# A change to a kernel

A Trainium2 kernel in Tile for eight cores. Each change is traced through the code before it is run; then its result is given, and at the end why.

## The inputs

From the reference program:

~~~python
kernel_name = 'mk_seq_postln_d1_jaxref_r8_d86d16'
_drawn_inputs = setup_float32
def setup_float32(seed: int=0):
    np.random.seed(seed)
    _w = jnp.asarray
    def _L0_attn_setup():
        import jax, jax.numpy as jnp
        import numpy as np
        B, S, D_IN, D_H = (8, 512, 128, 128)
        def _uniform(k, shape, bound):
            return jax.random.uniform(k, shape, jnp.float32, -bound, bound)
        def log_g(v):
            return jnp.where(v >= 0, jnp.log(jnp.where(v >= 0, v + 0.5, 1.0)), -jax.nn.softplus(-v))
        key = jax.random.key(0)
        ks = jax.random.split(key, 5)
        stdv = 1.0 / np.sqrt(D_IN)
        x = jax.random.normal(ks[0], (B, S, D_IN), jnp.float32)
        Wz = _uniform(ks[1], (D_H, D_IN), stdv)
        bz = _uniform(ks[2], (D_H,), stdv)
        Wh = _uniform(ks[3], (D_H, D_IN), stdv)
        bh = _uniform(ks[4], (D_H,), stdv)
        return {'x': x, 'Wz': Wz, 'bz': bz, 'Wh': Wh, 'bh': bh}
    _L0_attn_in = _L0_attn_setup()
    def _L0_ffn_setup():
        import jax, jax.numpy as jnp
        import numpy as np
        B, T, E, C, H, G = (2, 256, 8, 128, 256, 16)
        key = jax.random.key(0)
        ks = jax.random.split(key, 7)
        return {'hidden_states': jax.random.normal(ks[0], (B, T, C), jnp.float32), 'w_red': jax.random.normal(ks[1], (C, G), jnp.float32) * 0.02, 'wg': jax.random.normal(ks[2], (E, G), jnp.float32), 'W1': jax.random.normal(ks[3], (E, C, H), jnp.float32) * 0.02, 'b1': jax.random.normal(ks[4], (E, H), jnp.float32) * 0.02, 'W2': jax.random.normal(ks[5], (E, H, C), jnp.float32) * 0.02, 'b2': jax.random.normal(ks[6], (E, C), jnp.float32) * 0.02}
    _L0_ffn_in = _L0_ffn_setup()
    _d = {'L0_attn_x': _L0_attn_in['x'], 'L0_attn_Wz': _L0_attn_in['Wz'], 'L0_attn_bz': _L0_attn_in['bz'], 'L0_attn_Wh': _L0_attn_in['Wh'], 'L0_attn_bh': _L0_attn_in['bh'], 'L0_ffn_w_red': _L0_ffn_in['w_red'], 'L0_ffn_wg': _L0_ffn_in['wg'], 'L0_ffn_W1': _L0_ffn_in['W1'], 'L0_ffn_b1': _L0_ffn_in['b1'], 'L0_ffn_W2': _L0_ffn_in['W2'], 'L0_ffn_b2': _L0_ffn_in['b2']}
    _x0 = _d['L0_attn_x']
    _d['L0_attn_x'] = jax.random.normal(jax.random.fold_in(jax.random.key(0), 1), (8, 512, 128), dtype=_x0.dtype)
    del _x0
    return _d
def setup_float32(seed=0):
    import zlib
    import numpy as np
    out = dict(_drawn_inputs(seed))
    spreads = {}
    factors = {'L0_attn_bz': 8.0,
     'L0_ffn_w_red': 8.0,
     'L0_ffn_wg': 8.0,
     'L0_ffn_W1': 8.0,
     'L0_ffn_b1': 8.0,
     'L0_ffn_W2': 8.0,
     'L0_ffn_b2': 8.0}
    for name, (base, spread) in spreads.items():
        noise = np.random.default_rng([zlib.crc32(name.encode()), seed]).standard_normal(out[name].shape)
        drawn = base * np.exp(spread * noise) if base else spread * noise
        out[name] = jnp.asarray(drawn.astype(out[name].dtype))
    for name, factor in factors.items():
        out[name] = (out[name] * factor).astype(out[name].dtype)
    return out
def setup_inputs():
    return {k: jnp.asarray(v).astype(jnp.bfloat16) for k, v in setup_float32(0).items()}
~~~

## The kernel

This version passes the check below.

~~~python
from concourse import mybir
F32 = mybir.dt.float32
BF16 = mybir.dt.bfloat16
U32 = mybir.dt.uint32
ALU = mybir.AluOpType
ACTF = mybir.ActivationFunctionType
AX = mybir.AxisListType
EPS = 1e-5
BIG = 1e30
def input_shard_spec():
    return {"L0_attn_x": (("core_a", "core_b", "hbm"), None, None)}
def kernel(tc, ins, outs):
    nc = tc.nc
    V, A, G, P = nc.vector, nc.scalar, nc.gpsimd, nc.tensor
    x = ins["L0_attn_x"]
    Wz, bz, Wh, bh = (ins["L0_attn_" + k] for k in ("Wz", "bz", "Wh", "bh"))
    w_red, wg, W1, b1, W2, b2 = (
        ins["L0_ffn_" + k] for k in ("w_red", "wg", "W1", "b1", "W2", "b2")
    )
    out = outs[0]
    with (
        tc.sbuf_pool(name="sb", bufs=1) as sb,
        tc.psum_pool(name="ps", bufs=1) as ps,
        tc.manual_schedule(),
    ):
        def bank(tag, shape, dt, name):
            return ps.tile(shape, dt, name=name, tag=tag, bufs=1)
        xin = sb.tile([128, 2, 2, 128], BF16, name="xin")
        xr = x[0, :, :].rearrange("(h p j) c -> h p j c", h=2, j=2)
        wzh = sb.tile([128, 2, 128], BF16, name="wzh")
        bias = sb.tile([128, 2], BF16, name="bias")
        wred = sb.tile([128, 16], BF16, name="wred")
        wgs = sb.tile([8, 16], BF16, name="wgs")
        w1 = sb.tile([128, 8, 128, 2], BF16, name="w1")
        w2 = sb.tile([128, 8, 2, 128], BF16, name="w2")
        def load(o, i):
            nc.sync.dma_start(out=o, in_=i)
        load(xin[:, 0], xr[0])
        load(wzh[:, 1], Wh[:, :])
        load(wzh[:, 0], Wz[:, :])
        load(bias[:, 1:2], bh[:].rearrange("(p o) -> p o", o=1))
        load(bias[:, 0:1], bz[:].rearrange("(p o) -> p o", o=1))
        load(xin[:, 1], xr[1])
        def const(eng, shape, dt, val, name):
            t = sb.tile(shape, dt, name=name)
            eng.memset(t[:], val)
            return t
        def diag(src, fill, name):
            t = sb.tile([128, 128], BF16, name=name)
            G.affine_select(out=t[:], in_=src[:], compare_op=ALU.is_equal, fill=fill, base=0,
                            pattern=[[-1, 128]], channel_multiplier=1)
            return t
        warm = const(V, [128, 1], F32, 0.0, "warm")
        dz = const(V, [128, 512], BF16, 0.0, "dz")
        A.activation(warm[:], warm[:], ACTF.Sigmoid)
        nb = const(G, [8, 4], F32, -BIG, "nb")
        for o in (0, 4):
            G.affine_select(out=nb[:], in_=nb[:], compare_op=ALU.not_equal, fill=0.0, base=-o,
                            pattern=[[-1, 4]], channel_multiplier=1)
        G.dma_start(out=wgs[:], in_=wg[:, :])
        G.dma_start(out=wred[:], in_=w_red[:, :])
        one = const(G, [128, 128], BF16, 1.0, "one")
        ident = diag(one, 0.0, "ident")
        mhalf = const(G, [128, 2], F32, -0.5, "mhalf")
        iota40 = const(G, [128, 40], F32, -1.0, "iota40")
        for o in (0, 32):
            G.iota(iota40[:, o : o + 8], pattern=[[1, 8]], base=0, channel_multiplier=0,
                   allow_small_or_imprecise_dtypes=True)
        b1a = const(V, [128, 4, 128, 2], BF16, 0.0, "b1a")
        identf = sb.tile([8, 8], F32, name="identf")
        A.copy(b1a[0:8].rearrange("e p q k -> e p (q k)"), nb[:, :, None].to_broadcast([8, 4, 256]))
        b2a = const(V, [128, 2, 128], BF16, 0.0, "b2a")
        four = const(V, [128, 128], BF16, 4.0, "four")
        ident4 = diag(four, 0.0, "ident4")
        identb = diag(four, 1e9, "identb")
        V.tensor_copy(identf[:], ident[0:8, 0:8])
        cb = sb.tile([128, 128], BF16, name="cb")
        V.tensor_scalar(cb[:], ident[:], -1.0 / 128, None, ALU.add)
        cf = sb.tile([128, 136], F32, name="cf")
        V.tensor_copy(cf[:, 0:128], cb[:])
        onehot = const(V, [128, 4, 128], BF16, 0.0, "onehot")
        epsb = const(V, [128, 1], F32, (EPS / 128.0) ** 0.5, "epsb")
        load(w1[:].rearrange("c e q k -> c e (q k)"), W1[:, :, :].rearrange("e c h -> c e h"))
        load(b1a[32:40].rearrange("e p q k -> e p (q k)"), b1[:, None, :].to_broadcast([8, 4, 256]))
        load(b2a[32:40], b2[:, None, :].to_broadcast([8, 2, 128]))
        load(
            w2[:].rearrange("q e k c -> q e (k c)"),
            W2[:, :, :].rearrange("e (q k) c -> q e (k c)", k=2),
        )
        xT = sb.tile([128, 2, 128, 2], BF16, name="xT")
        xTf = sb.tile([128, 2, 128, 2], F32, name="xTf")
        H = sb.tile([128, 2, 128, 2], F32, name="H")
        bsc = sb.tile([128, 4], F32, name="bsc")
        wT = sb.tile([128, 2, 128], BF16, name="wT")
        gate = [{}, {}]
        ndum = [0]
        def copy(eng, o, i):
            (A.copy if eng is A else V.tensor_copy)(o, i)
        def dummy(tag, n, cols=128):
            if n == 0:
                return
            ndum[0] += 1
            pd = bank(tag, [128, 512], F32, f"pd{ndum[0]}")
            for _ in range(n):
                P.matmul(pd[:, 0:cols], lhsT=dz[:, 0:128], rhs=dz[:, 0:cols], start=True, stop=True)
        def xpose(h):
            px = bank(f"b{h}", [128, 2, 128], BF16, f"px{h}")
            for j in range(2):
                P.transpose(px[:, j], xin[:, h, j], ident[:])
            copy((V, A)[h], xT[:, h], px[:].rearrange("d j p -> d p j"))
        def proj(h, which=((1, "p"), (0, "z"))):
            rhs = xT[:, h].rearrange("d p j -> d (p j)")
            for i, name in which:
                tag = ("p10", "p11", "b2", "b3")[2 * h + 1 - i]
                kp = bank(tag, [128, 256], F32, f"kp{h}{name}")
                gate[h][name] = kp
                P.matmul(kp[:], lhsT=wT[:, i], rhs=rhs, start=True, stop=True)
        def gates_act(h):
            kp, kz = gate[h]["p"], gate[h]["z"]
            for n in ("sg", "zs", "a", "g", "b"):
                gate[h][n] = sb.tile([128, 256], F32, name=f"{n}{h}")
            A.activation(gate[h]["sg"][:], kp[:], ACTF.Sigmoid, bias=bsc[:, 1:2])
            A.activation(gate[h]["zs"][:], kz[:], ACTF.Sigmoid, bias=bsc[:, 0:1])
            A.activation(gate[h]["a"][:], kz[:], ACTF.Sigmoid, bias=bsc[:, 2:3], scale=-1.0)
        def gates_dve(h):
            g = gate[h]
            V.scalar_tensor_tensor(g["g"][:], g["p"][:], bsc[:, 3:4], g["sg"][:], ALU.add, ALU.max)
            V.tensor_tensor(g["b"][:], g["g"][:], g["zs"][:], ALU.mult)
        def scan(h):
            init = 0.5 if h == 0 else H[:, 0, 127, 1:2]
            V.tensor_tensor_scan(
                H[:, h].rearrange("d p j -> d (p j)"), gate[h]["a"][:], gate[h]["b"][:],
                init, ALU.mult, ALU.add,
            )
        every = [sb.tile([128, 8, 256], BF16, name=f"every{h}") for h in range(2)]
        ots = [sb.tile([128, 256], BF16, name=f"ot{h}") for h in range(2)]
        S = [{}, {}]
        def T(h, name, shape, dt=F32):
            t = sb.tile(shape, dt, name=f"{name}_{h}")
            S[h][name] = t
            return t
        def yx(h):
            if h == 0:
                S[h]["psy"] = [bank(t, [128, 136], F32, f"psy0{t}")[:] for t in ("b0", "p11")]
            else:
                t = bank("b1", [128, 2, 136], F32, "psy1")
                S[h]["psy"] = [t[:, 0], t[:, 1]]
            for j in range(2):
                y = S[h]["psy"][j]
                P.matmul(y, lhsT=xTf[:, h, :, j], rhs=cf[:], start=True, stop=False)
                if h == 1:
                    yh(h, j)
        def yh(h, j):
            P.matmul(S[h]["psy"][j], lhsT=H[:, h, :, j], rhs=cf[:], start=False, stop=True)
        def logits(h):
            lg = T(h, "lg", [128, 2, 8])
            for j in range(2):
                V.tensor_copy(lg[:, j], S[h]["psy"][j][:, 128:136])
        def squares(h):
            psy = S[h]["psy"]
            ssq = T(h, "ssq", [128, 2])
            junk = T(h, "junk", [128, 2, 128])
            rstd = T(h, "rstd", [128, 2])
            for j in range(2):
                A.activation(junk[:, j], psy[j][:, 0:128], ACTF.Square, scale=128.0 ** -0.5, bias=epsb[:],
                             accum_out=ssq[:, j : j + 1])
                G.tensor_tensor(rstd[:, j : j + 1], ssq[:, j : j + 1], mhalf[:, 0:1], ALU.pow)
        def argmax(h):
            lg = S[h]["lg"]
            mx = T(h, "mx", [128, 2, 8])
            ix = T(h, "ix", [128, 2, 8], U32)
            D = T(h, "D", [128, 2, 2, 128], BF16)
            for j in range(2):
                V.max(mx[:, j], lg[:, j])
            for j in range(2):
                V.max_index(ix[:, j], mx[:, j], lg[:, j])
            for j in range(2):
                V.tensor_scalar(D[:, j, 0], ident4[:], ix[:, j, 0:1], None, ALU.is_gt)
                V.tensor_scalar(D[:, j, 1], identb[:], ix[:, j, 0:1], None, ALU.is_le)
        def hot(h):
            ix = S[h]["ix"]
            for j in range(2):
                V.tensor_scalar(onehot[:, 2 * h + j, 0:40], iota40[:], ix[:, j, 0:1], None, ALU.is_equal)
        def ohT(h, eng):
            pso = bank(("p11", "b3")[h], [128, 2, 128], F32, f"pso{h}")
            oh = T(h, "oh", [128, 256], BF16)
            for j in range(2):
                P.matmul(pso[:, j], lhsT=onehot[:, 2 * h + j], rhs=ident[:], start=True, stop=True)
            copy(eng, oh[:], pso[:].rearrange("e j t -> e (j t)"))
        def x1mul(h):
            psy, rstd = S[h]["psy"], S[h]["rstd"]
            x1 = T(h, "x1", [128, 2, 128], BF16)
            for j in range(2):
                if h == 0:
                    A.activation(x1[:, j], psy[j][:, 0:128], ACTF.Copy, scale=rstd[:, j : j + 1])
                else:
                    V.tensor_scalar(x1[:, j], psy[j][:, 0:128], rstd[:, j : j + 1], None, ALU.mult)
        def xmask(h):
            x1, D = S[h]["x1"], S[h]["D"]
            xm = T(h, "xm", [128, 2, 256], BF16)
            if h == 0:
                px = [bank(t, [128, 2, 128], F32, f"psx{t}")[:] for t in ("b2", "b3")]
            else:
                t = bank("b3", [128, 2, 2, 128], F32, "psx1")
                px = [t[:, 0], t[:, 1]]
            for j in range(2):
                P.matmul(px[j], lhsT=x1[:, j], rhs=D[:, j].rearrange("t s u -> t (s u)"),
                         start=True, stop=True)
            for j in range(2):
                copy((V, A)[j] if h == 0 else V, xm[:, :, j * 128 : (j + 1) * 128], px[j])
        def score_a(h):
            lg, rstd, mx = (S[h][k] for k in ("lg", "rstd", "mx"))
            nh = T(h, "nh", [128, 2])
            bi = T(h, "bi", [128, 2])
            th = T(h, "th", [128, 2, 8])
            G.tensor_scalar(nh[:], rstd[:], -0.5, None, ALU.mult)
            G.tensor_tensor(bi[:], mx[:, :, 0], nh[:], ALU.mult)
            G.tensor_scalar(bi[:], bi[:], -1.0, None, ALU.mult)
            for j in range(2):
                A.activation(th[:, j], lg[:, j], ACTF.Tanh,
                             bias=bi[:, j : j + 1], scale=nh[:, j : j + 1])
        def score_b(h):
            th, ix = S[h]["th"], S[h]["ix"]
            sr = T(h, "sr", [128, 2])
            m = T(h, "m", [128, 2, 2])
            w = T(h, "w", [128, 2, 2])
            V.tensor_scalar(th[:], th[:], 1.0, None, ALU.add)
            V.tensor_scalar(m[:, :, 0], ix[:, :, 0], 4.0, None, ALU.is_lt)
            V.reciprocal(th[:], th[:])
            V.tensor_scalar(m[:, :, 1], ix[:, :, 0], 4.0, None, ALU.is_ge)
            V.tensor_reduce(sr[:], th[:], AX.X, ALU.add)
            V.tensor_scalar(sr[:], sr[:], 2.0, -8.0, ALU.mult, ALU.add)
            V.reciprocal(sr[:], sr[:])
            V.tensor_tensor(w[:], m[:], sr[:, :, None].to_broadcast([128, 2, 2]), ALU.mult)
        def l1(h, q):
            oh, xm = S[h]["oh"], S[h]["xm"]
            gh = S[h].get("gh") or T(h, "gh", [128, 8, 256], BF16)
            p1 = bank(f"p1{q}", [128, 4, 256], F32, f"p1_{h}{q}")
            for i in range(4):
                p, k = 2 * q + i // 2, i % 2
                P.matmul(p1[:, i], lhsT=w1[:, p, :, k], rhs=xm[:, 0], start=True, stop=False)
                P.matmul(p1[:, i], lhsT=w1[:, 4 + p, :, k], rhs=xm[:, 1], start=False, stop=False)
                P.matmul(p1[:, i], lhsT=b1a[:, p, :, k], rhs=oh[:], start=False, stop=True)
            A.activation(
                gh[:, 4 * q : 4 * q + 4].rearrange("a i t -> a (i t)"),
                p1[:].rearrange("a i t -> a (i t)"), ACTF.Gelu,
            )
        def l2(h, j, lo, hi):
            oh, gh = S[h]["oh"], S[h]["gh"]
            js = slice(j * 128, (j + 1) * 128)
            if lo == 0:
                p2 = bank(f"b{h + 2 * j}", [128, 2, 128], F32, f"p2_{h}{j}")
                S[h]["p2", j] = p2
                P.matmul(p2[:], lhsT=oh[:, js], rhs=b2a[:], start=True, stop=False)
            p2 = S[h]["p2", j]
            for i in range(lo, hi):
                p, k = i // 2, i % 2
                P.matmul(p2[:], lhsT=gh[:, i, js], rhs=w2[:, p::4, k, :], start=False, stop=(i == 7))
        def ln2(h, j):
            w, x1 = S[h]["w"], S[h]["x1"]
            if j == 0:
                T(h, "z", [128, 2, 128])
                T(h, "mv", [128, 2, 2])
                T(h, "st", [128, 2, 6])
                T(h, "r2", [128, 2])
            z, mv, st, r2, p2 = (S[h][k] for k in ("z", "mv", "st", "r2", ("p2", j)))
            js = slice(j * 128, (j + 1) * 128)
            V.scalar_tensor_tensor(z[:, j], p2[:, 0], w[:, j, 0:1], x1[:, j], ALU.mult, ALU.add)
            V.scalar_tensor_tensor(z[:, j], p2[:, 1], w[:, j, 1:2], z[:, j], ALU.mult, ALU.add)
            V.bn_stats(st[:, j], z[:, j])
            V.bn_aggr(mv[:, j], st[:, j])
            V.tensor_scalar(r2[:, j : j + 1], mv[:, j, 1:2], EPS, None, ALU.add)
            G.tensor_tensor(r2[:, j : j + 1], r2[:, j : j + 1], mhalf[:, 0:1], ALU.pow)
        def norm2(h, j):
            z, mv, r2 = (S[h][k] for k in ("z", "mv", "r2"))
            V.tensor_scalar(ots[h][:, j * 128 : (j + 1) * 128], z[:, j], mv[:, j, 0:1],
                            r2[:, j : j + 1], ALU.subtract, ALU.mult)
        def wtrans(i, tag, eng):
            pw = bank(tag, [128, 128], BF16, f"pw{i}")
            P.transpose(pw[:], wzh[:, i], ident[:])
            copy(eng, wT[:, i], pw[:])
        dummy("p10", 3, 512)
        dummy("p10", 2)
        xpose(0)
        dummy("p10", 3)
        wtrans(1, "b2", V)
        sq = sb.tile([8, 16], F32, name="wgsq")
        ssq = sb.tile([8, 1], F32, name="wgssq")
        wgn = sb.tile([8, 16], F32, name="wgn")
        wrT = sb.tile([16, 128], F32, name="wrT")
        wgT = sb.tile([16, 8], F32, name="wgT")
        A.activation(sq[:], wgs[:], ACTF.Square, accum_out=ssq[:])
        G.tensor_scalar(ssq[:], ssq[:], 1e-8, None, ALU.max)
        G.tensor_tensor(ssq[:], ssq[:], mhalf[0:8, 0:1], ALU.pow)
        pr = bank("b1", [16, 128], F32, "pr")
        P.matmul(pr[:], lhsT=wred[:], rhs=cb[:], start=True, stop=True)
        dummy("p10", 2)
        wtrans(0, "b3", A)
        V.tensor_copy(bsc[:, 1:2], bias[:, 1:2])
        V.tensor_scalar(bsc[:, 3:4], bias[:, 1:2], 0.5, None, ALU.add)
        V.tensor_copy(wrT[:], pr[:])
        V.tensor_scalar(wgn[:], wgs[:], ssq[:, 0:1], None, ALU.mult)
        pg = bank("b0", [16, 8], F32, "pg")
        P.transpose(pg[:], wgn[:], identf[:])
        proj(0, ((1, "p"),))
        V.tensor_copy(wgT[:], pg[:])
        V.tensor_copy(bsc[:, 0:1], bias[:, 0:1])
        V.tensor_scalar(bsc[:, 2:3], bias[:, 0:1], -1.0, None, ALU.mult)
        dummy("b0", 2)
        proj(0, ((0, "z"),))
        pwr = bank("b0", [128, 8], F32, "pwr")
        P.matmul(pwr[:], lhsT=wrT[:], rhs=wgT[:], start=True, stop=True)
        V.tensor_copy(cf[:, 128:136], pwr[:])
        G.tensor_copy(xTf[:, 0], xT[:, 0])
        gates_act(0)
        xpose(1)
        yx(0)
        dummy("b1", 6)
        proj(1)
        gates_dve(0)
        scan(0)
        G.tensor_copy(xTf[:, 1], xT[:, 1])
        gates_act(1)
        dummy("b1", 8)
        yh(0, 0)
        yh(0, 1)
        gates_dve(1)
        logits(0)
        squares(0)
        argmax(0)
        dummy("b1", 24)
        x1mul(0)
        hot(0)
        xmask(0)
        ohT(0, A)
        scan(1)
        score_a(0)
        A.activation(warm[:], warm[:], ACTF.Gelu)
        l1(0, 0)
        yx(1)
        logits(1)
        squares(1)
        argmax(1)
        hot(1)
        l1(0, 1)
        ohT(1, V)
        x1mul(1)
        xmask(1)
        score_b(0)
        score_a(1)
        score_b(1)
        l2(0, 0, 0, 4)
        l2(0, 1, 0, 4)
        l1(1, 0)
        l2(0, 0, 4, 8)
        l2(0, 1, 4, 8)
        l1(1, 1)
        outr = out[:, :, :].rearrange("r (h p j) c -> h p r (j c)", h=2, j=2)
        with tc.collective(
            replica_groups=[list(range(8))], shared_outs=[every[0][:], every[1][:]], sems=2
        ) as cc:
            def send(h):
                cc.remote_dma_broadcast_einops(
                    every[h][:], ots[h][:], remote_sem=cc.sems[h], repeat="R p f -> S p R f"
                )
                cc.wait_inc(cc.sems[h], 16, acquire=[every[h][:]])
                nc.sync.dma_start(out=outr[h], in_=every[h][:])
            ln2(0, 0)
            ln2(0, 1)
            norm2(0, 0)
            norm2(0, 1)
            send(0)
            l2(1, 0, 0, 4)
            l2(1, 1, 0, 4)
            l2(1, 0, 4, 8)
            l2(1, 1, 4, 8)
            ln2(1, 0)
            ln2(1, 1)
            norm2(1, 0)
            norm2(1, 1)
            send(1)
~~~

## The check

Each version is built for the chip and then run in the instruction-level simulator with its race detector on. The run must end, and the outputs must be finite and agree with the reference within bounds. A version can fail by a data race, a semaphore race, a deadlock, NaN or inf, wrong values, a read of memory that it has not written, or a refusal by the build. The simulator fills memory that was never written with NaN and refuses most reads of bytes that still belong to an earlier tile. Tile gives a tile its slot at its first write; tiles of one tag take their slots in the order in which the code first writes them, while other ready work may be reordered; a deadlock over slots is found when the kernel is built.

## Change 1, to the kernel above

~~~diff
--- before.py
+++ after.py
@@ -53,33 +53,28 @@
         warm = const(V, [128, 1], F32, 0.0, "warm")
         dz = const(V, [128, 512], BF16, 0.0, "dz")
         A.activation(warm[:], warm[:], ACTF.Sigmoid)
-        nb = const(G, [8, 4], F32, -BIG, "nb")
-        for o in (0, 4):
-            G.affine_select(out=nb[:], in_=nb[:], compare_op=ALU.not_equal, fill=0.0, base=-o,
-                            pattern=[[-1, 4]], channel_multiplier=1)
+        one = const(G, [128, 128], BF16, 1.0, "one")
+        ident = diag(one, 0.0, "ident")
         G.dma_start(out=wgs[:], in_=wg[:, :])
         G.dma_start(out=wred[:], in_=w_red[:, :])
-        one = const(G, [128, 128], BF16, 1.0, "one")
-        ident = diag(one, 0.0, "ident")
         mhalf = const(G, [128, 2], F32, -0.5, "mhalf")
-        iota40 = const(G, [128, 40], F32, -1.0, "iota40")
-        for o in (0, 32):
-            G.iota(iota40[:, o : o + 8], pattern=[[1, 8]], base=0, channel_multiplier=0,
-                   allow_small_or_imprecise_dtypes=True)
-        b1a = const(V, [128, 4, 128, 2], BF16, 0.0, "b1a")
         identf = sb.tile([8, 8], F32, name="identf")
-        A.copy(b1a[0:8].rearrange("e p q k -> e p (q k)"), nb[:, :, None].to_broadcast([8, 4, 256]))
-        b2a = const(V, [128, 2, 128], BF16, 0.0, "b2a")
-        four = const(V, [128, 128], BF16, 4.0, "four")
-        ident4 = diag(four, 0.0, "ident4")
-        identb = diag(four, 1e9, "identb")
         V.tensor_copy(identf[:], ident[0:8, 0:8])
         cb = sb.tile([128, 128], BF16, name="cb")
         V.tensor_scalar(cb[:], ident[:], -1.0 / 128, None, ALU.add)
         cf = sb.tile([128, 136], F32, name="cf")
         V.tensor_copy(cf[:, 0:128], cb[:])
+        big = const(V, [8, 16], F32, 1e4, "big")
+        b1a = const(V, [128, 4, 128, 2], BF16, 0.0, "b1a")
+        nb = const(G, [8, 4], F32, -BIG, "nb")
+        for o in (0, 4):
+            G.affine_select(out=nb[:], in_=nb[:], compare_op=ALU.not_equal, fill=0.0, base=-o,
+                            pattern=[[-1, 4]], channel_multiplier=1)
+        b2a = const(V, [128, 2, 128], BF16, 0.0, "b2a")
+        four = const(V, [128, 128], BF16, 4.0, "four")
         onehot = const(V, [128, 4, 128], BF16, 0.0, "onehot")
         epsb = const(V, [128, 1], F32, (EPS / 128.0) ** 0.5, "epsb")
+        iota40 = sb.tile([128, 40], F32, name="iota40")
         load(w1[:].rearrange("c e q k -> c e (q k)"), W1[:, :, :].rearrange("e c h -> c e h"))
         load(b1a[32:40].rearrange("e p q k -> e p (q k)"), b1[:, None, :].to_broadcast([8, 4, 256]))
         load(b2a[32:40], b2[:, None, :].to_broadcast([8, 2, 128]))
@@ -161,19 +156,31 @@
             ssq = T(h, "ssq", [128, 2])
             junk = T(h, "junk", [128, 2, 128])
             rstd = T(h, "rstd", [128, 2])
-            for j in range(2):
-                A.activation(junk[:, j], psy[j][:, 0:128], ACTF.Square, scale=128.0 ** -0.5, bias=epsb[:],
-                             accum_out=ssq[:, j : j + 1])
-                G.tensor_tensor(rstd[:, j : j + 1], ssq[:, j : j + 1], mhalf[:, 0:1], ALU.pow)
+            if h == 0:
+                for j in range(2):
+                    A.activation(junk[:, j], psy[j][:, 0:128], ACTF.Square, scale=128.0 ** -0.5,
+                                 bias=epsb[:], accum_out=ssq[:, j : j + 1])
+                    G.tensor_tensor(rstd[:, j : j + 1], ssq[:, j : j + 1], mhalf[:, 0:1], ALU.pow)
+            else:
+                bst = T(h, "bst", [128, 2, 6])
+                bmv = T(h, "bmv", [128, 2, 2])
+                for j in range(2):
+                    V.bn_stats(bst[:, j], psy[j][:, 0:128])
+                for j in range(2):
+                    V.bn_aggr(bmv[:, j], bst[:, j])
+                V.tensor_scalar(ssq[:], bmv[:, :, 1], EPS, None, ALU.add)
+                G.tensor_tensor(rstd[:], ssq[:], mhalf[:], ALU.pow)
         def argmax(h):
             lg = S[h]["lg"]
             mx = T(h, "mx", [128, 2, 8])
             ix = T(h, "ix", [128, 2, 8], U32)
+            for j in range(2):
+                V.max(mx[:, j], lg[:, j])
+            for j in range(2):
+                V.max_index(ix[:, j], mx[:, j], lg[:, j])
+        def masks(h):
+            ix = S[h]["ix"]
             D = T(h, "D", [128, 2, 2, 128], BF16)
-            for j in range(2):
-                V.max(mx[:, j], lg[:, j])
-            for j in range(2):
-                V.max_index(ix[:, j], mx[:, j], lg[:, j])
             for j in range(2):
                 V.tensor_scalar(D[:, j, 0], ident4[:], ix[:, j, 0:1], None, ALU.is_gt)
                 V.tensor_scalar(D[:, j, 1], identb[:], ix[:, j, 0:1], None, ALU.is_le)
@@ -282,44 +289,51 @@
         dummy("p10", 3, 512)
         dummy("p10", 2)
         xpose(0)
-        dummy("p10", 3)
-        wtrans(1, "b2", V)
+        dummy("p10", 2)
+        wtrans(1, "b2", A)
+        dummy("p10", 2)
+        proj(0, ((1, "p"),))
+        wtrans(0, "b3", V)
         sq = sb.tile([8, 16], F32, name="wgsq")
         ssq = sb.tile([8, 1], F32, name="wgssq")
         wgn = sb.tile([8, 16], F32, name="wgn")
         wrT = sb.tile([16, 128], F32, name="wrT")
         wgT = sb.tile([16, 8], F32, name="wgT")
         A.activation(sq[:], wgs[:], ACTF.Square, accum_out=ssq[:])
-        G.tensor_scalar(ssq[:], ssq[:], 1e-8, None, ALU.max)
         G.tensor_tensor(ssq[:], ssq[:], mhalf[0:8, 0:1], ALU.pow)
         pr = bank("b1", [16, 128], F32, "pr")
         P.matmul(pr[:], lhsT=wred[:], rhs=cb[:], start=True, stop=True)
-        dummy("p10", 2)
-        wtrans(0, "b3", A)
+        dummy("b0", 1)
         V.tensor_copy(bsc[:, 1:2], bias[:, 1:2])
         V.tensor_scalar(bsc[:, 3:4], bias[:, 1:2], 0.5, None, ALU.add)
+        proj(0, ((0, "z"),))
         V.tensor_copy(wrT[:], pr[:])
-        V.tensor_scalar(wgn[:], wgs[:], ssq[:, 0:1], None, ALU.mult)
+        V.tensor_copy(bsc[:, 0:1], bias[:, 0:1])
+        V.tensor_scalar(bsc[:, 2:3], bias[:, 0:1], -1.0, None, ALU.mult)
+        gates_act(0)
+        G.tensor_copy(xTf[:, 0], xT[:, 0])
+        V.scalar_tensor_tensor(wgn[:], big[:], ssq[:, 0:1], wgs[:], ALU.min, ALU.mult)
+        dummy("b0", 2)
         pg = bank("b0", [16, 8], F32, "pg")
         P.transpose(pg[:], wgn[:], identf[:])
-        proj(0, ((1, "p"),))
         V.tensor_copy(wgT[:], pg[:])
-        V.tensor_copy(bsc[:, 0:1], bias[:, 0:1])
-        V.tensor_scalar(bsc[:, 2:3], bias[:, 0:1], -1.0, None, ALU.mult)
-        dummy("b0", 2)
-        proj(0, ((0, "z"),))
+        xpose(1)
         pwr = bank("b0", [128, 8], F32, "pwr")
         P.matmul(pwr[:], lhsT=wrT[:], rhs=wgT[:], start=True, stop=True)
+        gates_dve(0)
         V.tensor_copy(cf[:, 128:136], pwr[:])
-        G.tensor_copy(xTf[:, 0], xT[:, 0])
-        gates_act(0)
-        xpose(1)
+        scan(0)
+        A.copy(b1a[0:8].rearrange("e p q k -> e p (q k)"), nb[:, :, None].to_broadcast([8, 4, 256]))
+        proj(1)
         yx(0)
-        dummy("b1", 6)
-        proj(1)
-        gates_dve(0)
-        scan(0)
         G.tensor_copy(xTf[:, 1], xT[:, 1])
+        for o in (0, 32):
+            if o == 0:
+                G.memset(iota40[:], -1.0)
+            G.iota(iota40[:, o : o + 8], pattern=[[1, 8]], base=0, channel_multiplier=0,
+                   allow_small_or_imprecise_dtypes=True)
+        ident4 = diag(four, 0.0, "ident4")
+        identb = diag(four, 1e9, "identb")
         gates_act(1)
         dummy("b1", 8)
         yh(0, 0)
@@ -327,30 +341,33 @@
         gates_dve(1)
         logits(0)
         squares(0)
+        scan(1)
         argmax(0)
-        dummy("b1", 24)
+        masks(0)
+        dummy("b1", 8)
+        yx(1)
+        dummy("b0", 4)
         x1mul(0)
         hot(0)
         xmask(0)
         ohT(0, A)
-        scan(1)
+        A.activation(warm[:], warm[:], ACTF.Gelu)
         score_a(0)
-        A.activation(warm[:], warm[:], ACTF.Gelu)
         l1(0, 0)
-        yx(1)
         logits(1)
         squares(1)
         argmax(1)
         hot(1)
+        masks(1)
         l1(0, 1)
         ohT(1, V)
         x1mul(1)
+        l2(0, 0, 0, 4)
+        l2(0, 1, 0, 4)
         xmask(1)
         score_b(0)
         score_a(1)
         score_b(1)
-        l2(0, 0, 0, 4)
-        l2(0, 1, 0, 4)
         l1(1, 0)
         l2(0, 0, 4, 8)
         l2(0, 1, 4, 8)
~~~

### Trace

1. The diff in order.
   - Setup: `one`/`ident` move ahead of the G DMAs. `nb`, `b1a`, `b2a`, `four` move down. `big` [8,16] is new. `iota40` becomes a bare tile. `ident4`, `identb` and `A.copy(b1a[0:8]...)` leave setup.
   - `squares`: h=1 uses `bn_stats`/`bn_aggr` with new `bst`, `bmv`. `argmax` is split, and `masks` now writes `D`.
   - Weight phase: `wtrans` engines swap, `proj(0)` and `gates_act(0)` move earlier, the 1e-8 clamp goes and `wgn` is computed with `big`. `dummy` calls move between p10, b0 and b1.
   - Middle: `xpose(1)`, `scan(0)`, `proj(1)`, `yx(0)` are reordered. `iota40`, `ident4`, `identb` are filled here.
   - Later: `scan(1)` and `yx(1)` move up, `dummy("b0", 4)` is new, `l2(0, *, 0, 4)` precedes `xmask(1)`, and the Gelu warmup precedes `score_a(0)`.

2. Moved constants: is each written before its first reader?
   - `ident` comes from G before `xpose(0)` and `identf`. `four` (V memset) precedes both later `diag` calls on G, and those precede `masks(0)`.
   - `iota40` gets `G.memset` at o=0 over all 40 columns, then iota at 0..7 and at 32..39; the memset is not repeated at o=32. `hot(0)` reads columns 0..39 afterwards, all written.
   - `nb` is filled on G before `A.copy`. `b1a` is zeroed on V before both the DMA into rows 32..39 and the A write into rows 0..7. `l1` comes after both.

3. `wgn`: `V.scalar_tensor_tensor(wgn[:], big[:], ssq[:, 0:1], wgs[:], ALU.min, ALU.mult)` gives min(1e4, ss^-0.5)·wg. The old form was max(ss,1e-8)^-0.5·wg, and 1e-8^-0.5 is 1e4, so the clamp is the same. The drawn `wg` rows are 16 normals times 8, so ss is not zero and no inf arises. All three operands sit on partitions 0..7 in SBUF, so the Trainium skill's VectorE warning about inputs in different quadrants is not met.

4. `squares(1)`: are the values the same? The old sum is Σ(y/√128 + √(EPS/128))² = mean(y²) + EPS + a cross term in Σy. `cb` is ident − 1/128; 127/128 and −1/128 are exact in bf16, so Σy is zero up to rounding. The variance from `bn_aggr` plus EPS is then the same number. `bn_stats` has one PSUM input on VectorE, which is legal. `ssq` is SBUF before G reads it, and `mhalf[:]` is [128,2], matching `rstd`. `junk_1` is neither written nor read. The new tiles are tens of bytes per partition.

5. Early PSUM slots, by tag.
   - p10: dummies, then kp0p; its readers are `gates_act(0)` and `gates_dve(0)`. The next p10 writer is `l1(0, 0)`, far later.
   - p11: kp0z, read only by A in `gates_act(0)`; then psy0[1] in `yx(0)`.
   - b0: px0 (V copy), pd, pd, pg (V copy to `wgT`), pwr (V copy to `cf`), psy0[0].
   - b1: pr (V copy `wrT`, before `xpose(1)`), px1 (A copy), dummies.
   - b2/b3: pw1 (A copy), pw0 (V copy), then kp1p, kp1z.
   Each reader stands in the code before the next writer of that tag, so these slots rotate.

6. Is there an engine cycle here? V reaches `wgn` and waits for G's pow, which waits for A's Square. A has only the `xT`-independent pw1 copy before Square, and that needs P's transpose of `wzh`. `gates_act(0)` needs kp0z, whose `wT[:, 0]` V copies before `wgn`, and `bsc`, also written before `wgn`. `gates_dve(0)` follows on V. No loop forms.

7. `yx(0)` leaves groups open in b0 and p11 until `yh(0, 0)` and `yh(0, 1)`. Does a start in between clear their bits? P issues only `dummy("b1", 8)` between them, in another bank. Both groups survive.

8. `yx(1)` now precedes `x1mul(0)`. The tile psy1 holds 2·136·4 = 1088 bytes in b1. For j=0, the start matmul then `yh` closes the group; for j=1, start clears the bank's bits but not j=0's data, as the Trainium skill's PSUM page states. It reads `H[:, 1]`, which V's `scan(1)` writes; that follows `logits(0)`, which needs only `yh(0, *)`. `xTf[:, 1]` and `cf` were written earlier.

9. `dummy("b0", 4)` stands before `x1mul(0)`, whose `A.activation(x1[:, j], psy[j][:, 0:128], ...)` for j=0 reads psy0[0], still in b0. Could this be a slot deadlock or an overwrite? The new pd takes its slot at its first matmul, once psy0[0] has been released by all its accessors, `x1mul(0)` included. So P stops until A has run `x1mul(0)` j=0. That instruction needs `rstd_0`, from `squares(0)` on A and pow on G, and psy0[0], finished by `yh(0, 0)`. Earlier work on A includes `gates_act(1)` and the squares; G's earlier work includes iota and the diags. None needs a P instruction after the dummy. The wait is one-way, and P's next work, `xmask(0)`, needs `x1` anyway. It closes provided a later-written A instruction may pass a blocked P instruction, which the check's wording on ready work allows.

10. Slots after that.
   - b0: pd (no reader), then p2_00.
   - b2: kp1p (last reader `gates_dve(1)`), psxb2 (V copy), p2_01.
   - b3: kp1z (A), psxb3 (A copy), pso1 (V copy in `ohT(1, V)`), psx1, p2_11.
   - p11: psy0[1] (last read by `x1mul(0)`), pso0 (A copy), p1_01, p1_11.
   - b1: psy1 (last read by `x1mul(1)`), p2_10.
   Moving `l2(0, *, 0, 4)` ahead of `xmask(1)` needs `gh` chunks 0..3 from `l1(0, 0)` and `oh_0`, both earlier. Its groups in b0 and b2 stay open while b3, p10 and p11 are written, so nothing clears them.

11. `masks(h)` precedes `xmask(h)` for both h, and `ix` is written in `argmax(h)`. `score_a(0)` after the Gelu warmup alters only table switches. The send phase is unchanged.

12. The values agree, every moved operand has its writer, and no bank is shared by two open groups. The riskiest new access is `dummy("b0", 4)` against psy0[0]; it closes on `x1mul(0)` depending on nothing P issues later. The remaining doubt is a build that would report that slot order as a deadlock. The forecast is a pass.

Verdict before the run: it passes the check (chance of passing: 77 in 100).

### Result

The version passed the check.

## Why change 1 passed

A near version was refused by the build:

~~~text
AssertionError: scalar_tensor_tensor: in0 and in1 cannot both be in PSUM; an instruction reads at most one non-scalar input from PSUM (copy one to SBUF first)
~~~

From that version to this one:

~~~diff
--- before.py
+++ after.py
@@ -163,9 +163,11 @@
                     G.tensor_tensor(rstd[:, j : j + 1], ssq[:, j : j + 1], mhalf[:, 0:1], ALU.pow)
             else:
+                bst = T(h, "bst", [128, 2, 6])
+                bmv = T(h, "bmv", [128, 2, 2])
                 for j in range(2):
-                    y = psy[j][:, 0:128]
-                    V.scalar_tensor_tensor(junk[:, j], y, 1.0 / 128, y, ALU.mult, ALU.mult,
-                                           accum_out=ssq[:, j : j + 1])
-                V.tensor_scalar(ssq[:], ssq[:], EPS, None, ALU.add)
+                    V.bn_stats(bst[:, j], psy[j][:, 0:128])
+                for j in range(2):
+                    V.bn_aggr(bmv[:, j], bst[:, j])
+                V.tensor_scalar(ssq[:], bmv[:, :, 1], EPS, None, ALU.add)
                 G.tensor_tensor(rstd[:], ssq[:], mhalf[:], ALU.pow)
         def argmax(h):
@@ -323,5 +325,4 @@
         scan(0)
         A.copy(b1a[0:8].rearrange("e p q k -> e p (q k)"), nb[:, :, None].to_broadcast([8, 4, 256]))
-        load(b1a[32:40].rearrange("e p q k -> e p (q k)"), b1[:, None, :].to_broadcast([8, 4, 256]))
         proj(1)
         yx(0)
~~~

The place closest to breaking is the new h=1 branch of `squares`, where VectorE takes the square statistic straight from the PSUM tile `psy1`. The near version did it with `V.scalar_tensor_tensor(junk[:, j], y, 1.0 / 128, y, ALU.mult, ALU.mult, ...)`, where `y` is `psy[j][:, 0:128]`. Both tensor inputs were in PSUM, and the build's message names that: "in0 and in1 cannot both be in PSUM". The Trainium skill's PSUM page gives the chip's side of the rule: of two PSUM tensor inputs to one VectorE instruction, the second reads as zeros with no error.

The line that keeps this version legal is `V.bn_stats(bst[:, j], psy[j][:, 0:128])`: one PSUM input and an SBUF output. `V.bn_aggr` and the EPS add then work on SBUF only. The value survives because each row of `cb` sums to zero (127/128 less 127 times 1/128), so the mean of y vanishes up to rounding and the variance equals the mean square.

The near diff also drops a second `load(b1a[32:40]...)` after `A.copy`; the build's message does not concern it.

The trace in hindsight. The forecast was right. Step 4 decided it: it counted one PSUM input for `bn_stats` and showed why the variance equals the old mean square. Step 10 slips in "while b3, p10 and p11 are written": while the groups in b0 and b2 are open only b3 (`xmask(1)`) and p10 (`l1(1, 0)`) are written, since `l1(0, 1)` stands before `l2(0, 0, 0, 4)` and `l1(1, 1)` after `l2(0, 1, 4, 8)`. Its conclusion that nothing clears those groups holds. Step 6 says that A has only the pw1 copy before Square; the setup `A.activation(warm[:], warm[:], ACTF.Sigmoid)` also stands before it, but needs only the memset of `warm`, so no cycle follows. Step 9 left open whether the build would report `dummy("b0", 4)` as a deadlock; the pass settles that it does not.

To carry over. When a VectorE reduction is moved onto a PSUM tile, count the non-scalar PSUM inputs of each new instruction, and check algebraically that the new statistic equals the old one, here a variance in place of a mean square on zero-mean rows.
